# Re-timing of the first-pass self-term evacuation and of the split of the input rows in a six-pass, hand-synchronised graph-network kernel

A Trainium2 kernel in raw Bass, reviewed for correctness before it was run.

## The reference

~~~python
import numpy as np
import jax
import jax.numpy as jnp
def _softmax(x, axis=-1):
    return jax.nn.softmax(x, axis=axis)
def _gelu(x):
    return jax.nn.gelu(x, approximate=True)
def _silu(x):
    return jax.nn.silu(x)
def _sigmoid(x):
    return jax.nn.sigmoid(x)
def _layernorm(x, axis=-1, eps=1e-05):
    m = jnp.mean(x, axis=axis, keepdims=True)
    v = jnp.var(x, axis=axis, keepdims=True)
    return (x - m) / jnp.sqrt(v + eps)
def _scatter_add(tgt, idx, src, axis=0):
    return tgt.at[idx].add(src)
def _segment_sum(src, seg, n):
    return jax.ops.segment_sum(src, seg, n)
kernel_name = 'mk_adj_resnorm_d4_adj_r2_22e05a'
def setup_inputs(seed: int=0):
    np.random.seed(seed)
    _w = jnp.asarray
    def _rec_inputs():
        import jax
        import jax.numpy as jnp
        _gk = jax.random.key(seed)
        x = -0.0005207 + 1.001 * jax.random.normal(jax.random.fold_in(_gk, 1), (4096, 128), jnp.float32)
        _w = (1.0 + jnp.arange(4096, dtype=jnp.float32)) ** (-0.5)
        _w = _w / _w.mean()
        _pij = jnp.clip(0.000976562 * _w[:, None] * _w[None, :], 0.0, 1.0)
        _a = jax.random.uniform(jax.random.fold_in(_gk, 2), (4096, 4096)) < _pij
        _a = jnp.logical_or(_a, jnp.eye(4096, dtype=bool))
        _af = _a.astype(jnp.float32)
        _af = _af * jax.random.uniform(jax.random.fold_in(_gk, 3), (4096, 4096), jnp.float32, 0.05, 1)
        adj = _af
        return (x, adj)
    x, adj = _rec_inputs()
    def _L0_gnn_setup():
        import jax, jax.numpy as jnp
        import numpy as np
        key = jax.random.key(seed)
        k1, k2, k3, k4 = jax.random.split(key, 4)
        n, in_dim, out_dim = (8192, 128, 128)
        h = jax.random.normal(k1, (n, in_dim), dtype=jnp.float32)
        adj = jax.random.uniform(k2, (n, n), dtype=jnp.float32)
        W_self = jax.random.normal(k3, (in_dim, out_dim), dtype=jnp.float32) * (1.0 / np.sqrt(in_dim))
        W_neigh = jax.random.normal(k4, (in_dim, out_dim), dtype=jnp.float32) * (1.0 / np.sqrt(in_dim))
        return {'h': h, 'adj': adj, 'W_self': W_self, 'W_neigh': W_neigh}
    _L0_gnn_all = _L0_gnn_setup()
    _L0_gnn_in = {k: v for k, v in _L0_gnn_all.items() if k in ('W_self', 'W_neigh')}
    del _L0_gnn_all
    def _L1_gnn_setup():
        import jax, jax.numpy as jnp
        import numpy as np
        N = 8192
        F_IN = 128
        F_OUT = 128
        key = jax.random.key(seed)
        k1, k2, k3, k4 = jax.random.split(key, 4)
        features = jax.random.normal(k1, (N, F_IN), dtype=jnp.float32)
        adj = jax.random.uniform(k2, (N, N), dtype=jnp.float32)
        kernel = jax.random.normal(k3, (F_IN, F_OUT), dtype=jnp.float32) * 0.02
        bias = jax.random.normal(k4, (F_OUT,), dtype=jnp.float32) * 0.02
        return {'features': features, 'adj': adj, 'kernel': kernel, 'bias': bias}
    _L1_gnn_all = _L1_gnn_setup()
    _L1_gnn_in = {k: v for k, v in _L1_gnn_all.items() if k in ('kernel', 'bias')}
    del _L1_gnn_all
    def _L2_gnn_setup():
        import jax, jax.numpy as jnp
        import numpy as np
        N = 4096
        D = 128
        key = jax.random.key(seed)
        kx, ka, kw1, kw2 = jax.random.split(key, 4)
        x = jax.random.normal(kx, (N, D), dtype=jnp.float32)
        A = jax.random.uniform(ka, (N, N), dtype=jnp.float32)
        s = 0.05
        W1 = jax.random.normal(kw1, (D, D), dtype=jnp.float32) * s
        b1 = jnp.zeros((D,), dtype=jnp.float32)
        W2 = jax.random.normal(kw2, (D, D), dtype=jnp.float32) * s
        b2 = jnp.zeros((D,), dtype=jnp.float32)
        return {'x': x, 'A': A, 'W1': W1, 'b1': b1, 'W2': W2, 'b2': b2}
    _L2_gnn_all = _L2_gnn_setup()
    _L2_gnn_in = {k: v for k, v in _L2_gnn_all.items() if k in ('W1', 'b1', 'W2', 'b2')}
    del _L2_gnn_all
    def _L3_gnn_setup():
        import jax, jax.numpy as jnp
        import numpy as np
        N = 8192
        U = 128
        AVG_DEGREE = 32
        key = jax.random.key(seed)
        kx, ka, kw = jax.random.split(key, 3)
        x = jax.random.normal(kx, (N, U), dtype=jnp.float32)
        adj = (jax.random.uniform(ka, (N, N)) < AVG_DEGREE / N).astype(jnp.float32)
        W = jax.random.normal(kw, (U, U), dtype=jnp.float32) * 0.05
        b = jnp.zeros((U,), dtype=jnp.float32)
        return {'x': x, 'adj': adj, 'W': W, 'b': b}
    _L3_gnn_all = _L3_gnn_setup()
    _L3_gnn_in = {k: v for k, v in _L3_gnn_all.items() if k in ('W', 'b')}
    del _L3_gnn_all
    return {'x': x, 'adj': adj, 'L0_gnn_W_self': _L0_gnn_in['W_self'], 'L0_gnn_W_neigh': _L0_gnn_in['W_neigh'], 'L1_gnn_kernel': _L1_gnn_in['kernel'], 'L1_gnn_bias': _L1_gnn_in['bias'], 'L2_gnn_W1': _L2_gnn_in['W1'], 'L2_gnn_b1': _L2_gnn_in['b1'], 'L2_gnn_W2': _L2_gnn_in['W2'], 'L2_gnn_b2': _L2_gnn_in['b2'], 'L3_gnn_W': _L3_gnn_in['W'], 'L3_gnn_b': _L3_gnn_in['b']}
def reference(x, adj, L0_gnn_W_self, L0_gnn_W_neigh, L1_gnn_kernel, L1_gnn_bias, L2_gnn_W1, L2_gnn_b1, L2_gnn_W2, L2_gnn_b2, L3_gnn_W, L3_gnn_b):
    import jax
    import jax.numpy as jnp
    def _L0_gnn_ref(h, adj, W_self, W_neigh):
        import jax, jax.numpy as jnp
        import numpy as np
        deg = jnp.clip(jnp.sum(adj, axis=1, keepdims=True), 1.0)
        h_neigh = adj @ h / deg
        return h @ W_self + h_neigh @ W_neigh
    def _L1_gnn_ref(features, adj, kernel, bias):
        import jax, jax.numpy as jnp
        import numpy as np
        N = 8192
        F_IN = 128
        F_OUT = 128
        xw = features @ kernel
        out = adj @ xw
        return jax.nn.relu(out + bias)
    def _L2_gnn_ref(x, A, W1, b1, W2, b2):
        import jax, jax.numpy as jnp
        import numpy as np
        N = 4096
        D = 128
        h = jax.nn.relu(jnp.matmul(A, jnp.matmul(x, W1)) + b1)
        h = jax.nn.relu(jnp.matmul(A, jnp.matmul(h, W2)) + b2)
        return h
    def _L3_gnn_ref(x, adj, W, b):
        import jax, jax.numpy as jnp
        import numpy as np
        N = 8192
        U = 128
        AVG_DEGREE = 32
        adj = jax.lax.stop_gradient(adj)
        neigh1 = adj @ x
        x1 = jax.nn.swish(neigh1 @ W + b)
        neigh2 = adj @ x1
        x2 = jax.nn.swish(neigh2 @ W + b)
        return x2
    x = _layernorm(x + _L0_gnn_ref(x, adj, L0_gnn_W_self, L0_gnn_W_neigh), axis=-1)
    x = _layernorm(x + _L1_gnn_ref(x, adj, L1_gnn_kernel, L1_gnn_bias), axis=-1)
    x = _layernorm(x + _L2_gnn_ref(x, adj, L2_gnn_W1, L2_gnn_b1, L2_gnn_W2, L2_gnn_b2), axis=-1)
    x = _layernorm(x + _L3_gnn_ref(x, adj, L3_gnn_W, L3_gnn_b), axis=-1)
    return x
_drawn_inputs = setup_inputs
def setup_inputs(seed=0):
    import zlib
    import numpy as np
    out = dict(_drawn_inputs(seed))
    spreads = {'L2_gnn_b1': (0.0, 0.1), 'L2_gnn_b2': (0.0, 0.1), 'L3_gnn_b': (0.0, 0.1)}
    factors = {}
    for name, (base, spread) in spreads.items():
        noise = np.random.default_rng([zlib.crc32(name.encode()), seed]).standard_normal(out[name].shape)
        drawn = base * np.exp(spread * noise) if base else spread * noise
        out[name] = jnp.asarray(drawn.astype(out[name].dtype))
    for name, factor in factors.items():
        out[name] = (out[name] * factor).astype(out[name].dtype)
    return out
~~~

## The kernel before

This version deadlocked:

~~~text
DeadlockException: Deadlock detected!
simulate(): machine quiescent with 15 timeline(s) still parked — deadlock:
  core 0 I-10001: parked on SemWait { wait: SyncWait { sync_type: semaphore, id: 114, ant_name: Some("raw_loaded6"), wait_mode: sem_ge_imm, wait_value: Some(48), wait_reg: None }, receive_overhead_ns: 11 }
  core 0 I-109: parked on SemWait { wait: SyncWait { sync_type: semaphore, id: 126, ant_name: Some("f_done"), wait_mode: sem_ge_imm, wait_value: Some(15), wait_reg: None }, receive_overhead_ns: 0 }
  core 0 I-12060: parked on SemWait { wait: SyncWait { sync_type: semaphore, id: 143, ant_name: Some("var_ready"), wait_mode: sem_ge_imm, wait_value: Some(1), wait_reg: None }, receive_overhead_ns: 35 }
  core 0 I-12062: parked on DeviceAcquire { device: Engine { engine: Pool, component: WAIT_STAGE }, role: OTHER, parts: DeviceParts { mask: 65535, mode: 0 } }
  core 0 I-12064: parked on DeviceAcquire { device: Engine { engine: Pool, component: WAIT_STAGE }, role: OTHER, parts: DeviceParts { mask: 65535, mode: 0 } }
  core 0 I-12066: parked on DeviceAcquire { device: Engine { engine: Pool, component: WAIT_STAGE }, role: OTHER, parts: DeviceParts { mask: 65535, mode: 0 } }
  core 0 I-12068: parked on DeviceAcquire { device: Engine { engine: Pool, component: WAIT_STAGE }, role: OTHER, parts: DeviceParts { mask: 65535, mode: 0 } }
[cut]
~~~

~~~python
import concourse.bass as bass
from concourse import mybir
from contextlib import ExitStack
def kernel_body(
    nc: bass.Bass,
    adj_tiles: bass.AP,
    x_blocks: bass.AP,
    x_t: bass.AP,
    W_self: bass.AP,
    W_neigh: bass.AP,
    L1_kernel: bass.AP,
    L1_bias: bass.AP,
    W1: bass.AP,
    b1: bass.AP,
    W2: bass.AP,
    b2: bass.AP,
    L3_W: bass.AP,
    L3_b: bass.AP,
    out: bass.AP,
):
    fp32 = mybir.dt.float32
    fp32r = mybir.dt.float32r
    ALU = mybir.AluOpType
    ACT = mybir.ActivationFunctionType
    P = 128
    D = x_t.shape[0]
    N = x_t.shape[1]
    CHUNKS, TILES = adj_tiles.shape[0], adj_tiles.shape[1]
    CW = N // CHUNKS
    BPC = CW // P
    BPT = 2
    TW = BPT * CW
    PASSES = 6
    LAST = PASSES - 1
    RAW = 8
    SPLIT = 8
    BANKS = 6
    EPS = 1e-5
    NORM = [0, 1, 3, 5]
    FIRST_ORDER = (
        [(0, i, q, False) for q in range(8) for i in (0, 1)]
        + [(0, 2, q, False) for q in range(8)]
        + [(0, 3, 3, False), (0, 3, 4, False), (0, 3, 5, False), (0, 3, 0, True), (0, 3, 6, False), (0, 3, 1, True),
           (0, 3, 7, False), (0, 3, 2, True)]
        + [(0, 4, 4, False), (0, 4, 0, True), (0, 4, 5, False), (0, 4, 1, True), (0, 4, 6, False), (0, 4, 2, True),
           (0, 4, 7, False), (0, 4, 3, True)]
        + [(0, 5, 5, False), (0, 5, 0, True), (0, 5, 1, True), (0, 5, 6, False), (0, 5, 2, True), (0, 5, 3, True),
           (0, 5, 7, False), (0, 5, 4, True)]
        + [(0, 6, 6, False), (0, 6, 0, True), (0, 6, 1, True), (0, 6, 2, True), (0, 6, 7, False), (0, 6, 3, True),
           (0, 6, 4, True), (0, 6, 5, True)]
        + [(0, 7, 7, False), (0, 7, 0, True), (0, 7, 1, True), (1, 2, 2, False), (0, 7, 2, True), (0, 7, 3, True),
           (1, 3, 3, False), (0, 7, 4, True), (0, 7, 5, True), (1, 4, 4, False), (0, 7, 6, True)]
    )
    NEXT_ORDER = (
        [(0, 1, 1, False), (0, 2, 1, False), (0, 5, 5, False), (0, 5, 6, False), (0, 5, 7, False)]
        + [(0, 0, 0, False), (0, 6, 6, False), (0, 1, 0, False), (0, 6, 7, False), (0, 2, 0, False), (0, 7, 7, False)]
        + [(0, i, q, True) for i in range(3, 7) for q in range(i)]
        + [(0, 7, 0, True), (0, 7, 1, True), (1, 2, 2, False), (0, 7, 2, True), (0, 7, 3, True), (1, 3, 3, False),
           (0, 7, 4, True), (0, 7, 5, True), (1, 4, 4, False), (0, 7, 6, True)]
    )
    def chunk(p, i):
        return i if p % 2 == 0 else CHUNKS - 1 - i
    STEPS = [(s + ahead, chunk(s + ahead, i), chunk(s + ahead, q), h, early and s < LAST, s == 0 and not early
              and ahead == 0)
             for s in range(PASSES) for ahead, i, q, early in (FIRST_ORDER if s == 0 else NEXT_ORDER)
             if s + ahead < PASSES for h in range(2)]
    TOTAL = len(STEPS)
    BEGUN = {}
    ENDED = {}
    SPLIT_NO = {}
    EARLY_NO = {}
    DEG_NO = {}
    BANK = {}
    BEFORE = {}
    FINISH = []
    last_of = {}
    for g, (p, r, k, h, e, whole) in enumerate(STEPS):
        last_of[p, r] = g
    free = [(b, None) for b in range(BANKS)]
    for g, (p, r, k, h, e, whole) in enumerate(STEPS):
        if p == 0:
            DEG_NO[g] = len(DEG_NO)
        if not whole:
            SPLIT_NO[g] = len(SPLIT_NO)
        if e:
            EARLY_NO[g] = len(EARLY_NO)
        for key in [(p, r)] + [(p + 1, r)] * e:
            if key not in BANK:
                BANK[key], BEFORE[key] = free.pop(0)
                BEGUN[key] = (g, key[0] - p)
            if last_of[key] == g:
                ENDED[key] = g
                free.append((BANK[key], key))
                FINISH.append(key)
    FINISH_NO = {key: m for m, key in enumerate(FINISH)}
    SPLIT_STEP = list(SPLIT_NO)
    DEG_LAST = {r: [g for g in DEG_NO if STEPS[g][1] == r][-1] for r in range(CHUNKS)}
    RESIDUAL_FROM = max(g for g in DEG_NO) + 1
    DEG_FIRST = {r: [g for g in DEG_NO if STEPS[g][1] == r][0] for r in range(CHUNKS)}
    DEG_ROWS_AT = 1
    Z_AT = 3
    SUM_AT = 8
    RDEG_AT = 8
    BIAS_AT = 9
    SILU_AT = 10
    NORM_AT = 11
    OP_HI_AT = 12
    OP_AT = 13
    TAIL = 14
    X_SPLIT_AT = 34
    ROWS_STEP = [6, 14] + [ENDED[0, r - 1] + 11 for r in range(2, CHUNKS)]
    ctx = ExitStack()
    with ctx:
        def sb(name, shape, dt=fp32):
            return ctx.enter_context(nc.sbuf_tensor(name, shape, dt))
        def pb(name, shape):
            return ctx.enter_context(nc.psum_tensor(name, shape, fp32))
        def sem(name):
            return ctx.enter_context(nc.semaphore(name))
        op_hi = sb("op_hi", [P, 2, N], fp32r)
        op_lo = sb("op_lo", [P, 2, N], fp32r)
        x_rows = sb("x_rows", [P, N])
        raw = sb("raw", [P, RAW, TW])
        adj_hi = sb("adj_hi", [P, SPLIT, TW], fp32r)
        adj_lo = sb("adj_lo", [P, SPLIT, TW], fp32r)
        deg_part = sb("deg_part", [P, 2, TW])
        deg_sum = sb("deg_sum", [P, CW])
        w_res = sb("w_res", [P, D])
        w_neigh = sb("w_neigh", [P, D])
        w_l1 = sb("w_l1", [P, D])
        w_1 = sb("w_1", [P, D])
        w_2 = sb("w_2", [P, D])
        w_3 = sb("w_3", [P, D])
        b_l1 = sb("b_l1", [P, D])
        b_1 = sb("b_1", [P, D])
        b_2 = sb("b_2", [P, D])
        b_3 = sb("b_3", [P, D])
        ident = sb("ident", [P, P])
        ones = sb("ones", [P, 1])
        minus_half = sb("minus_half", [P, BPC])
        xt = sb("xt", [P, CW])
        t_agg = sb("t_agg", [P, 2, CW])
        t_y = sb("t_y", [P, 2, CW])
        t_x = sb("t_x", [P, CW])
        t_aux = sb("t_aux", [P, CW])
        rdeg = sb("rdeg", [P, BPC])
        stats = sb("stats", [P, 2, BPC, 6])
        moments = sb("moments", [P, 2, BPC, 2])
        var_eps = sb("var_eps", [P, 2, BPC])
        rstd = sb("rstd", [P, 2, BPC])
        shift = sb("shift", [P, 2, BPC])
        acc = pb("acc", [P, BANKS, CW])
        z_rows = pb("z_rows", [P, 2, CW])
        WEIGHTS = [(w_res[:], W_self), (w_neigh[:], W_neigh), (w_l1[:], L1_kernel), (w_1[:], W1), (w_2[:], W2),
                   (w_3[:], L3_W), (b_l1[:], L1_bias.rearrange("d o -> (d o)").partition_broadcast(P)),
                   (b_1[:], b1.rearrange("d o -> (d o)").partition_broadcast(P)),
                   (b_2[:], b2.rearrange("d o -> (d o)").partition_broadcast(P)),
                   (b_3[:], L3_b.partition_broadcast(P))]
        W_OF = [w_neigh, w_l1, w_1, w_2, w_3, w_3]
        B_OF = [None, b_l1, b_1, b_2, b_3, b_3]
        x_loaded = [sem(f"x_loaded{k}") for k in range(CHUNKS)]
        raw_loaded = [sem(f"raw_loaded{s}") for s in range(RAW)]
        w_loaded = sem("w_loaded")
        xt_loaded = sem("xt_loaded")
        stored = sem("stored")
        ident_zeroed = sem("ident_zeroed")
        ident_ready = sem("ident_ready")
        ones_ready = sem("ones_ready")
        half_ready = sem("half_ready")
        w_res_ready = sem("w_res_ready")
        hi_ready = sem("hi_ready")
        lo_ready = sem("lo_ready")
        f_done = sem("f_done")
        e_done = sem("e_done")
        deg_step = sem("deg_step")
        deg_ready = sem("deg_ready")
        rows_done = sem("rows_done")
        rows_out = sem("rows_out")
        agg_out = sem("agg_out")
        deg_rows_done = sem("deg_rows_done")
        z_done = sem("z_done")
        deg_clip = sem("deg_clip")
        rdeg_ready = sem("rdeg_ready")
        res_ready = sem("res_ready")
        zb_ready = sem("zb_ready")
        silu_ready = sem("silu_ready")
        y_ready = sem("y_ready")
        stats_ready = sem("stats_ready")
        moments_ready = sem("moments_ready")
        var_ready = sem("var_ready")
        rstd_ready = sem("rstd_ready")
        shift_ready = sem("shift_ready")
        edge_norm_ready = sem("edge_norm_ready")
        norm_ready = sem("norm_ready")
        op_hi_ready = sem("op_hi_ready")
        op_ready = sem("op_ready")
        block = ctx.enter_context(nc.Block())
        def cols(t, c):
            return t[:, c * CW:(c + 1) * CW]
        def op_cols(t, p, c):
            return t[:, p % 2, c * CW:(c + 1) * CW]
        def op_block(t, p, j):
            return t[:, p % 2, j * P:(j + 1) * P]
        def rows4(t):
            return t.rearrange("p (b d) -> p b d", b=BPC)
        def norm_no(m):
            return NORM.index(m // CHUNKS) * CHUNKS + m % CHUNKS
        def op_no(p, k):
            return k if p == 0 else CHUNKS + FINISH_NO[p - 1, k]
        def wait_raw(eng, g):
            eng.wait_ge(raw_loaded[g % RAW], 16 * (g // RAW + 1))
        def wait_split_used(eng, s):
            g = SPLIT_STEP[s]
            if g in EARLY_NO:
                eng.wait_ge(e_done, EARLY_NO[g] + 1)
            else:
                eng.wait_ge(f_done, g + 1)
        @block.sync
        def _(sp):
            def load_x(k):
                sp.dma_start(cols(x_rows, k), cols(x_blocks, k)).then_inc(x_loaded[k], 16)
            for g, (p, r, k, h, e, whole) in enumerate(STEPS):
                if g % 4 == 0 and g // 4 < CHUNKS:
                    load_x(g // 4)
                if g >= RAW:
                    before = g - RAW
                    if STEPS[before][5]:
                        sp.wait_ge(f_done, before + 1)
                    else:
                        sp.wait_ge(lo_ready, SPLIT_NO[before] + 1)
                    if before in DEG_NO:
                        sp.wait_ge(deg_step, DEG_NO[before] + 1)
                sp.dma_start(raw[:, g % RAW, :], adj_tiles[r, 2 * k + h]).then_inc(raw_loaded[g % RAW], 16)
        @block.tensor
        def _(pe):
            def begin(key, g):
                first = BEGUN[key][0] == g
                if first and BEFORE[key] is not None:
                    pe.wait_ge(agg_out, FINISH_NO[BEFORE[key]] + 1)
                return first
            def whole_step(g, p, r, k, h):
                first, ends = begin((p, r), g), ENDED[p, r] == g
                bank = acc[:, BANK[p, r], :]
                pe.wait_ge(x_loaded[k], 16)
                wait_raw(pe, g)
                for b in range(BPT):
                    j = k * BPC + h * BPT + b
                    last = nc.tensor.matmul(bank, x_rows[:, j * P:(j + 1) * P], raw[:, g % RAW, b * CW:(b + 1) * CW],
                                            start=first and b == 0, stop=ends and b == BPT - 1)
                last.then_inc(f_done, 1)
            def split_step(g, p, r, k, h, done):
                first, ends = begin((p, r), g), ENDED[p, r] == g
                bank = acc[:, BANK[p, r], :]
                s = SPLIT_NO[g]
                pe.wait_ge(op_ready, op_no(p, k) + 1)
                pe.wait_ge(hi_ready, s + 1)
                for b in range(BPT):
                    j = k * BPC + h * BPT + b
                    a_hi = adj_hi[:, s % SPLIT, b * CW:(b + 1) * CW]
                    nc.tensor.matmul(bank, op_block(op_hi, p, j), a_hi, start=first and b == 0, stop=False)
                    nc.tensor.matmul(bank, op_block(op_lo, p, j), a_hi, start=False, stop=False)
                pe.wait_ge(lo_ready, s + 1)
                for b in range(BPT):
                    j = k * BPC + h * BPT + b
                    last = nc.tensor.matmul(bank, op_block(op_hi, p, j), adj_lo[:, s % SPLIT, b * CW:(b + 1) * CW],
                                            start=False, stop=ends and b == BPT - 1)
                last.then_inc(done, 1)
            def rows_of_x(m):
                pe.wait_ge(w_res_ready, 1)
                pe.wait_ge(xt_loaded, 16 * (m + 1))
                if m > 0:
                    pe.wait_ge(rows_out, m)
                for b in range(BPC):
                    last = nc.tensor.matmul(z_rows[:, 1, b * D:(b + 1) * D], xt[:, b * P:(b + 1) * P], w_res[:],
                                            start=True, stop=True)
                last.then_inc(rows_done, 1)
            def degrees(m):
                pe.wait_ge(deg_ready, m + 1)
                if m > 0:
                    pe.wait_ge(y_ready, BPC * m)
                for b in range(BPC):
                    last = nc.tensor.matmul(z_rows[:, 0, b:b + 1], deg_sum[:, b * P:(b + 1) * P], ones[:], start=True,
                                            stop=True)
                last.then_inc(deg_rows_done, 1)
            def times_weight(m):
                p = FINISH[m][0]
                pe.wait_ge(agg_out, m + 1)
                bank = z_rows[:, 0 if p == 0 else m % 2, :]
                if p == 0:
                    pe.wait_ge(deg_clip, m + 1)
                elif m == CHUNKS:
                    pe.wait_ge(y_ready, BPC * CHUNKS)
                elif m == CHUNKS + 1:
                    pe.wait_ge(rows_out, CHUNKS)
                else:
                    pe.wait_ge(zb_ready, m - CHUNKS - 1)
                for b in range(BPC):
                    last = nc.tensor.matmul(bank[:, b * D:(b + 1) * D], t_agg[:, m % 2, b * P:(b + 1) * P],
                                            W_OF[p][:], start=True, stop=True)
                last.then_inc(z_done, 1)
            for g in range(0, TOTAL + 2 * Z_AT, 2):
                for m, key in enumerate(FINISH):
                    if g < TOTAL + 2 and key[0] == 0 and g - ENDED[key] == DEG_ROWS_AT:
                        degrees(m)
                    if g - ENDED[key] == Z_AT:
                        times_weight(m)
                if g in ROWS_STEP:
                    if g == ROWS_STEP[0]:
                        pe.wait_ge(ones_ready, 1)
                        pe.wait_ge(w_loaded, 16 * len(WEIGHTS))
                    rows_of_x(ROWS_STEP.index(g))
                if g >= TOTAL:
                    continue
                for v in (g, g + 1):
                    p, r, k, h, e, whole = STEPS[v]
                    if whole:
                        whole_step(v, p, r, k, h)
                    else:
                        split_step(v, p, r, k, h, f_done)
                if e:
                    for v in (g, g + 1):
                        split_step(v, p + 1, r, k, STEPS[v][3], e_done)
        @block.scalar
        def _(act):
            def split_x(k):
                act.wait_ge(x_loaded[k], 16)
                nc.scalar.copy(op_cols(op_hi, 0, k), cols(x_rows, k)).then_inc(op_hi_ready, 1)
            def sum_out(m):
                key = FINISH[m]
                act.wait_ge(f_done, ENDED[key] + 1)
                if m > 1:
                    act.wait_ge(z_done, m - 1)
                nc.scalar.copy(t_agg[:, m % 2, :], acc[:, BANK[key], :]).then_inc(agg_out, 1)
            def self_rows(m):
                act.wait_ge(rows_done, m + 1)
                if m > 0:
                    act.wait_ge(y_ready, BPC * m)
                nc.scalar.copy(t_aux[:], z_rows[:, 1, :]).then_inc(rows_out, 1)
                if m + 1 < CHUNKS:
                    xt_load(m + 1)
            def after(m, at):
                p, c = FINISH[m]
                if at == SUM_AT:
                    sum_out(m)
                if p == 0 and at == SUM_AT:
                    self_rows(m)
                if p == 4 and at == SILU_AT:
                    act.wait_ge(zb_ready, m - CHUNKS + 1)
                    if m > 4 * CHUNKS:
                        act.wait_ge(op_ready, m + CHUNKS)
                    nc.scalar.activation(t_x[:], t_y[:, m % 2, :], ACT.Silu).then_inc(silu_ready, 1)
                if p == LAST and at == SILU_AT:
                    act.wait_ge(zb_ready, m - CHUNKS + 1)
                    if m > LAST * CHUNKS:
                        act.wait_ge(y_ready, BPC * CHUNKS + m - 3 * CHUNKS)
                    nc.scalar.activation(t_aux[:], t_y[:, m % 2, :], ACT.Silu).then_inc(silu_ready, 1)
                if p in (0, LAST) and at == OP_HI_AT:
                    act.wait_ge(shift_ready, norm_no(m) % (2 * CHUNKS) + 1)
                    if p == 0 and m > 0:
                        act.wait_ge(op_ready, CHUNKS + m)
                    if m > LAST * CHUNKS:
                        act.wait_ge(stored, 16 * (m - LAST * CHUNKS))
                    for b in range(BPC):
                        blk = slice(b * D, (b + 1) * D)
                        nc.scalar.activation(t_x[:, blk], t_y[:, m % 2, blk], ACT.Identity, bias=shift[:, m % 2, b:b + 1],
                                             scale=rstd[:, m % 2, b:b + 1]).then_inc(edge_norm_ready, 1)
                if p < LAST and at == OP_HI_AT:
                    dst = op_cols(op_hi, p + 1, c)
                    if p == 0:
                        act.wait_ge(edge_norm_ready, BPC * (m + 1))
                        nc.scalar.copy(dst, t_x[:]).then_inc(op_hi_ready, 1)
                    if p in (1, 3):
                        act.wait_ge(norm_ready, BPC * (m % CHUNKS + 1 + (CHUNKS if p == 3 else 0)))
                        nc.scalar.copy(dst, cols(x_rows, c)).then_inc(op_hi_ready, 1)
                    if p == 2:
                        act.wait_ge(zb_ready, m - CHUNKS + 1)
                        nc.scalar.activation(dst, t_y[:, m % 2, :], ACT.Relu).then_inc(op_hi_ready, 1)
                    if p == 4:
                        act.wait_ge(silu_ready, m - 4 * CHUNKS + 1)
                        nc.scalar.copy(dst, t_x[:]).then_inc(op_hi_ready, 1)
                if p == LAST and at == OP_HI_AT:
                    act.wait_ge(edge_norm_ready, BPC * (m - 4 * CHUNKS + 1))
                    act.dma_start(out[c * CW:(c + 1) * CW, :].rearrange("(b p) d -> p b d", p=P),
                                  rows4(t_x[:])).then_inc(stored, 16)
            def xt_load(m):
                if m > 0:
                    act.wait_ge(rows_done, m)
                act.dma_start(xt[:], cols(x_t, FINISH[m][1])).then_inc(xt_loaded, 16)
            for dst, src in WEIGHTS[:2]:
                act.dma_start(dst, src).then_inc(w_loaded, 16)
            xt_load(0)
            for dst, src in WEIGHTS[2:]:
                act.dma_start(dst, src).then_inc(w_loaded, 16)
            for g in range(TOTAL + TAIL):
                for m, key in enumerate(FINISH):
                    after(m, g - ENDED[key])
                if g % 2 == 0 and 0 <= g - X_SPLIT_AT < 2 * CHUNKS:
                    split_x((g - X_SPLIT_AT) // 2)
                if g in SPLIT_NO:
                    s = SPLIT_NO[g]
                    wait_raw(act, g)
                    if s >= SPLIT:
                        wait_split_used(act, s - SPLIT)
                    nc.scalar.copy(adj_hi[:, s % SPLIT, :], raw[:, g % RAW, :]).then_inc(hi_ready, 1)
            act.wait_ge(stored, 16 * CHUNKS)
        @block.vector
        def _(dve):
            def split_x(k):
                dve.wait_ge(op_hi_ready, k + 1)
                nc.vector.tensor_tensor(op_cols(op_lo, 0, k), cols(x_rows, k), op_cols(op_hi, 0, k).bitcast(fp32),
                                        ALU.subtract).then_inc(op_ready, 1)
            def degree(g, r):
                wait_raw(dve, g)
                src = raw[:, g % RAW, :]
                sums = deg_part[:, r % 2, :]
                if g == DEG_FIRST[r]:
                    if r > 1:
                        dve.wait_ge(deg_ready, r - 1)
                    nc.vector.tensor_copy(sums, src).then_inc(deg_step, 1)
                else:
                    dve.wait_ge(deg_step, DEG_NO[g])
                    nc.vector.tensor_tensor(sums, sums, src, ALU.add).then_inc(deg_step, 1)
                if g == DEG_LAST[r]:
                    dve.wait_ge(deg_step, DEG_NO[g] + 1)
                    if r > 0:
                        dve.wait_ge(deg_rows_done, r)
                    nc.vector.tensor_tensor(deg_sum[:], sums[:, 0:CW], sums[:, CW:TW], ALU.add).then_inc(deg_ready, 1)
            def moments_of(m):
                v = norm_no(m)
                for b in range(BPC):
                    nc.vector.bn_stats(stats[:, m % 2, b, :], t_y[:, m % 2, b * D:(b + 1) * D]).then_inc(stats_ready, 1)
                dve.wait_ge(stats_ready, BPC * (v + 1))
                for b in range(BPC):
                    nc.vector.bn_aggr(moments[:, m % 2, b, :], stats[:, m % 2, b, :]).then_inc(moments_ready, 1)
                dve.wait_ge(moments_ready, BPC * (v + 1))
                nc.vector.tensor_scalar(var_eps[:, m % 2, :], moments[:, m % 2, :, 1], EPS, None, ALU.add).then_inc(var_ready, 1)
            def after(m, at):
                p, c = FINISH[m]
                y = t_y[:, m % 2, :]
                if p == 0 and at == RDEG_AT:
                    dve.wait_ge(deg_rows_done, m + 1)
                    nc.vector.tensor_scalar(rdeg[:], z_rows[:, 0, 0:BPC], 1.0, None, ALU.max).then_inc(deg_clip, 1)
                    dve.wait_ge(deg_clip, m + 1)
                    nc.vector.reciprocal(rdeg[:], rdeg[:]).then_inc(rdeg_ready, 1)
                if p == 0 and at == BIAS_AT:
                    dve.wait_ge(rdeg_ready, m + 1)
                    if m > 1:
                        dve.wait_ge(edge_norm_ready, BPC * (m - 1))
                    dve.wait_ge(z_done, m + 1)
                    dve.wait_ge(rows_out, m + 1)
                    for b in range(BPC):
                        blk = slice(b * D, (b + 1) * D)
                        nc.vector.scalar_tensor_tensor(out=y[:, blk], in0=z_rows[:, 0, blk], scalar=rdeg[:, b:b + 1],
                                                       in1=t_aux[:, blk], op0=ALU.mult,
                                                       op1=ALU.add).then_inc(y_ready, 1)
                    dve.wait_ge(y_ready, BPC * (m + 1))
                    moments_of(m)
                if p > 0 and at == BIAS_AT:
                    dve.wait_ge(z_done, m + 1)
                    if m > LAST * CHUNKS + 1:
                        dve.wait_ge(edge_norm_ready, BPC * (m - 4 * CHUNKS - 1))
                    nc.vector.tensor_tensor(rows4(y), rows4(z_rows[:, m % 2, :]),
                                            B_OF[p][:].unsqueeze(1).broadcast_to([P, BPC, D]),
                                            ALU.add).then_inc(zb_ready, 1)
                if p in (1, 3) and at == BIAS_AT:
                    dve.wait_ge(zb_ready, m - CHUNKS + 1)
                    if p == 1:
                        dve.wait_ge(res_ready, m - CHUNKS + 1)
                    nc.vector.scalar_tensor_tensor(out=y, in0=y, scalar=0.0, in1=cols(x_rows, c), op0=ALU.max,
                                                   op1=ALU.add).then_inc(y_ready, 1)
                    dve.wait_ge(y_ready, BPC * CHUNKS + norm_no(m) - CHUNKS + 1)
                    moments_of(m)
                if p == LAST and at == SILU_AT:
                    dve.wait_ge(silu_ready, m - 4 * CHUNKS + 1)
                    nc.vector.tensor_tensor(y, t_aux[:], cols(x_rows, c), ALU.add).then_inc(y_ready, 1)
                    dve.wait_ge(y_ready, BPC * CHUNKS + norm_no(m) - CHUNKS + 1)
                    moments_of(m)
                if p in (0, LAST) and at == NORM_AT:
                    dve.wait_ge(rstd_ready, norm_no(m) + 1)
                    nc.vector.scalar_tensor_tensor(out=shift[:, m % 2, :], in0=moments[:, m % 2, :, 0], scalar=-1.0, in1=rstd[:, m % 2, :],
                                                   op0=ALU.mult, op1=ALU.mult).then_inc(shift_ready, 1)
                if p in (1, 3) and at == NORM_AT:
                    dve.wait_ge(rstd_ready, norm_no(m) + 1)
                    for b in range(BPC):
                        nc.vector.tensor_scalar(x_rows[:, c * CW + b * D:c * CW + (b + 1) * D],
                                                y[:, b * D:(b + 1) * D], moments[:, m % 2, b, 0:1], rstd[:, m % 2, b:b + 1],
                                                ALU.subtract, ALU.mult).then_inc(norm_ready, 1)
                if p < LAST and at == OP_AT:
                    dve.wait_ge(op_hi_ready, m + CHUNKS + 1)
                    hi = op_cols(op_hi, p + 1, c).bitcast(fp32)
                    lo = op_cols(op_lo, p + 1, c)
                    if p in (1, 3):
                        nc.vector.tensor_tensor(lo, cols(x_rows, c), hi, ALU.subtract).then_inc(op_ready, 1)
                    if p == 2:
                        nc.vector.scalar_tensor_tensor(out=lo, in0=y, scalar=0.0, in1=hi, op0=ALU.max,
                                                       op1=ALU.subtract).then_inc(op_ready, 1)
                    if p in (0, 4):
                        nc.vector.tensor_tensor(lo, t_x[:], hi, ALU.subtract).then_inc(op_ready, 1)
            for g in range(TOTAL + TAIL):
                for m, key in enumerate(FINISH):
                    after(m, g - ENDED[key])
                if g == 4:
                    dve.wait_ge(ident_ready, 1)
                    dve.wait_ge(w_loaded, 16 * len(WEIGHTS))
                    nc.vector.tensor_tensor(w_res[:], w_res[:], ident[:], ALU.add).then_inc(w_res_ready, 1)
                if g % 2 == 0 and 0 <= g - X_SPLIT_AT < 2 * CHUNKS:
                    split_x((g - X_SPLIT_AT) // 2)
                if g in SPLIT_NO:
                    s = SPLIT_NO[g]
                    dve.wait_ge(hi_ready, s + 1)
                    nc.vector.tensor_tensor(adj_lo[:, s % SPLIT, :], raw[:, g % RAW, :],
                                            adj_hi[:, s % SPLIT, :].bitcast(fp32), ALU.subtract).then_inc(lo_ready, 1)
                if g in DEG_NO:
                    degree(g, STEPS[g][1])
        @block.gpsimd
        def _(pool):
            nc.gpsimd.memset(ident[:], 0.0).then_inc(ident_zeroed, 1)
            pool.wait_ge(ident_zeroed, 1)
            nc.gpsimd.affine_select(out=ident[:], in_=ident[:], compare_op=ALU.not_equal, fill=1.0, base=0,
                                    pattern=[[-1, P]], channel_multiplier=1).then_inc(ident_ready, 1)
            nc.gpsimd.memset(ones[:], 1.0).then_inc(ones_ready, 1)
            nc.gpsimd.memset(minus_half[:], -0.5).then_inc(half_ready, 1)
            pool.wait_ge(half_ready, 1)
            for m in range(len(NORM) * CHUNKS):
                if CHUNKS <= m < 2 * CHUNKS:
                    c = FINISH[m][1]
                    if m == CHUNKS:
                        pool.wait_ge(f_done, RESIDUAL_FROM)
                        pool.wait_ge(op_ready, 2 * CHUNKS)
                    nc.gpsimd.tensor_tensor(cols(x_rows, c), op_cols(op_hi, 1, c).bitcast(fp32),
                                            op_cols(op_lo, 1, c).bitcast(fp32), ALU.add).then_inc(res_ready, 1)
                pool.wait_ge(var_ready, m + 1)
                nc.gpsimd.tensor_tensor(rstd[:, m % 2, :], var_eps[:, m % 2, :], minus_half[:], ALU.pow).then_inc(rstd_ready, 1)
def kernel(x, adj, L0_gnn_W_self, L0_gnn_W_neigh, L1_gnn_kernel, L1_gnn_bias, L2_gnn_W1, L2_gnn_b1, L2_gnn_W2,
           L2_gnn_b2, L3_gnn_W, L3_gnn_b):
    import numpy as _np
    import concourse.bacc as _bacc
    from concourse import mybir as _mybir
    from concourse.bass_utils import run_bass_kernel_spmd as _run
    P, CW, BPT = 128, 512, 2
    x, adj = _np.asarray(x), _np.asarray(adj)
    n, d = x.shape
    tiles = adj.T.reshape(n // (BPT * P), BPT, P, n // CW, CW).transpose(3, 0, 2, 1, 4)
    arrays = {
        "adj_tiles": tiles.reshape(n // CW, n // (BPT * P), P, BPT * CW),
        "x_blocks": x.reshape(n // P, P, d).transpose(1, 0, 2).reshape(P, n * d // P),
        "x_t": x.T,
        "W_self": L0_gnn_W_self, "W_neigh": L0_gnn_W_neigh, "L1_kernel": L1_gnn_kernel,
        "L1_bias": _np.asarray(L1_gnn_bias).reshape(d, 1), "W1": L2_gnn_W1,
        "b1": _np.asarray(L2_gnn_b1).reshape(d, 1), "W2": L2_gnn_W2, "b2": _np.asarray(L2_gnn_b2).reshape(d, 1),
        "L3_W": L3_gnn_W, "L3_b": _np.asarray(L3_gnn_b),
    }
    arrays = {name: _np.ascontiguousarray(a) for name, a in arrays.items()}
    nc = _bacc.Bacc("TRN2", target_bir_lowering=False, num_devices=1)
    args = [nc.dram_tensor(name, a.shape, _mybir.dt.from_np(a.dtype), kind="ExternalInput").ap()
            for name, a in arrays.items()]
    args.append(nc.dram_tensor("out", (n, d), _mybir.dt.float32, kind="ExternalOutput").ap())
    kernel_body(nc, *args)
    r = _run(nc, [arrays], core_ids=[0])
    return r.results[0]["out"]
~~~

## The change

The kernel runs six adjacency products as one stream of half-chunk steps and starts each next pass early on tiles that are already loaded. The change evacuates the first chunk's `x @ (W_self + I)` rows shortly after the matmul that makes them, so that the shared PSUM bank and `xt` are free for the second chunk. It also moves the hi/lo split of the input rows earlier, so that all eight chunks are split before the first normalised chunk of pass 0 needs its place in the `op_hi_ready` and `op_ready` counts.

~~~diff
--- before.py
+++ after.py
@@ -106,9 +106,9 @@
     NORM_AT = 11
     OP_HI_AT = 12
     OP_AT = 13
     TAIL = 14
-    X_SPLIT_AT = 34
+    X_SPLIT_AT = 20
     ROWS_STEP = [6, 14] + [ENDED[0, r - 1] + 11 for r in range(2, CHUNKS)]
     ctx = ExitStack()
     with ctx:
         def sb(name, shape, dt=fp32):
@@ -341,9 +341,9 @@
             def after(m, at):
                 p, c = FINISH[m]
                 if at == SUM_AT:
                     sum_out(m)
-                if p == 0 and at == SUM_AT:
+                if p == 0 and m > 0 and at == SUM_AT:
                     self_rows(m)
                 if p == 4 and at == SILU_AT:
                     act.wait_ge(zb_ready, m - CHUNKS + 1)
                     if m > 4 * CHUNKS:
@@ -393,8 +393,10 @@
                 act.dma_start(dst, src).then_inc(w_loaded, 16)
             for g in range(TOTAL + TAIL):
                 for m, key in enumerate(FINISH):
                     after(m, g - ENDED[key])
+                if g == ROWS_STEP[0] + 2:
+                    self_rows(0)
                 if g % 2 == 0 and 0 <= g - X_SPLIT_AT < 2 * CHUNKS:
                     split_x((g - X_SPLIT_AT) // 2)
                 if g in SPLIT_NO:
                     s = SPLIT_NO[g]
~~~

## The check

The check is the build for the chip, then a run in the instruction-level simulator with its race detector on. The run must end, and the outputs must be finite and agree with the reference within bounds. The ways it can end:

A. it passes
B. a data race: two accesses to the same memory (SBUF, PSUM or DRAM) that nothing orders, a PSUM bank conflict among them
C. a semaphore race: a wait that different increments can meet, or an increment or clear that is not ordered with a wait and can change what the wait sees
D. deadlock or hang: instructions wait on each other for ever, whether the build finds the cycle, the simulator stops, or the run times out
E. NaN or inf turns up in an output or on the way
F. wrong values: finite, but they differ from the reference by more than the check allows
G. a read of memory that was never written or still holds another tile's data, or an access out of bounds
H. the build refuses the kernel: no space, an operand or instruction that the hardware rules do not allow, or a check of the builder such as low-precision accumulation
I. the chip stops the program with an error

## The review, before the run

The sizes are CHUNKS=8, CW=512, BPC=4 and TOTAL=134+4·78+72=518. Pass 0 ends its rows at steps 29, 31, 47, 63, 79, 95, 111 and 133. Pass 1 ends at 145, 149, 153, 161, 169, 179, 191 and 211, and passes 2 to 4 repeat that pattern.

**The old stop.** SP was parked on `f_done` 15 because PE at step 14 ran `rows_of_x(1)`, which waits for `rows_out` 1. ACT gave that only at step 37. Now `self_rows(0)` runs at ACT step 8 and needs `rows_done` 1 from PE step 6. That needs `w_res_ready` from DVE step 4 and weight DMAs queued before the loop. `rows_of_x(1)` then gets `rows_out` 1, and `xt_load(1)` supplies `xt_loaded` 32. The guard `m > 0` keeps each `self_rows` to one call.

**Order of the split counts.** `op_no(0,k)=k`, so all eight splits must precede m=0. ACT splits at 20..34 and its m=0 copy is at 41. DVE splits at 20..34 and its m=0 `op_lo` is at 42. Counts 1..8 and then 9 line up. With 34, DVE at 42 would have waited for `op_hi_ready` 9 while ACT at 43 waited for `op_ready` 9. `x_loaded[7]` is issued at SP step 28, which needs `f_done` 20 and DVE through step 19. There is no cycle.

**Deadlock elsewhere (least trusted).** With PE held at step G, RAW=8 and SPLIT=8 let ACT and DVE reach `after` at step G+8.
- `times_weight` at end+3 needs ACT and DVE at end+8, which is G+5.
- At PE step 32, `times_weight(0)` needs step 37 work and `degrees(1)` needs `y_ready` 4 from DVE 38. Raw tiles through 39 are available with `f_done` 32.
- Bank reuse waits for `agg_out` at end+8 and begins no earlier than end+1. Among the tightest are (1,1) at 146 against 153 and (2,3) at 162 against 169.
- Operand waits need DVE at end+13. The tightest are chunk 4 at 168 against 174 and chunk 5 at 160 against 166. Chunk 7 at 144 needs 146.
- `rows_of_x(m)` for m≥2 is at end(m-1)+11 and its release is at end(m-1)+8.

**`t_aux`.** ACT writes chunk 0 at step 8 and DVE reads it at 38 behind `rows_out` 1. `self_rows(1)` overwrites only after `y_ready` 4.

**`z_rows`.** Bank 1 holds `rows_of_x(1)` from step 14 until ACT 39. No other matmul uses bank 1 in pass 0, and `times_weight(9)` waits for `rows_out` 8. Bank 0 alternates degrees and products behind `deg_clip` and `y_ready`, and later passes use `zb_ready, m - CHUNKS - 1`.

**`raw`, `adj_hi`, `adj_lo`.** SP waits for `f_done` or `lo_ready`, plus `deg_step`. ACT waits for `e_done` or `f_done` of the step eight splits earlier.

**`op_hi`, `op_lo`, `x_rows`.** A half is overwritten only after `f_done` passes the older pass. Pool rewrites `x_rows` after `f_done` 134 and `op_ready` 16, past all whole-step reads and both engines' splits.

**`t_y`, `t_x`, `rstd`, `shift`.** Two-deep reuse is covered by `edge_norm_ready` or by DVE's earlier `op_hi_ready` wait. `t_x` is covered by `op_ready`, by `stored`, or by `shift_ready`, which follows DVE's last read.

**Semaphores.** Each compute semaphore has one incrementing engine. `w_loaded` is waited only at its total of 160. `xt_loaded`, `stored` and each `raw_loaded` slot have one DMA in flight.

**Build and memory.** No new kind of instruction or allocation appears, and the previous version reached simulation. SBUF is about 206 KiB per partition. PSUM is six `acc` banks plus two.

**Values.** Each row receives all eight k chunks in each pass. The residual is rebuilt from hi+lo, the degree is clipped at 1, and biased variance plus EPS matches the reference. The three-product split should keep nearly fp32 accuracy. The bound is not shown, so some doubt remains.

Chances: A 80%, B 6%, C 2%, D 6%, E 1%, F 3%, G 1%, H 1%, I 0%.

Forecast: A

## The result

The version passed the check.

## Why

The earlier version shows what the first half of the change had to repair. Its log parks one instruction on `f_done` 15 and another on `raw_loaded6` 48. The code supplies the rest, since the printed log is cut.

**The `z_rows` bank 1 handshake.** `ROWS_STEP` begins `[6, 14]`. On PE, `rows_of_x(1)` stands before the matmuls of step 14 and waits for `xt_loaded` 32 and then, with `pe.wait_ge(rows_out, m)`, for 1. Both come from `self_rows(0)`. On ACT, the old `self_rows(0)` stood at step 29+8=37, behind `sum_out(0)`, which waits for `f_done` 30. PE therefore stopped with `f_done` at 14 and ACT could never reach the increment. SP at step 22 wants `f_done` 15 and tile 22 is slot 6 at count 48, which matches both parked waits.

The new `if g == ROWS_STEP[0] + 2:` puts `self_rows(0)` at ACT step 8. It needs only `rows_done` 1 from PE step 6. That step depends on DVE step 4 and on weight DMAs queued before the loop. `xt_load(m + 1)` inside it then supplies `xt_loaded` 32. The `m > 0` guard keeps the call single, so `rows_out` still counts one per chunk.

**The split counts.** `op_no(0, k)` is `k`, and the first normalised chunk is `CHUNKS + 0`, so all eight splits must come first on both engines. They now sit at steps 20 to 34. ACT's copy for m=0 is at 41 and DVE's `op_lo` at 42, so these are the ninth increments.

With 34, ACT would have made its m=0 copy after four splits and one more split at 42, leaving `op_hi_ready` at 6. Next in its order, at 43, ACT waits for `shift_ready` 2 and then for `op_ready` 9. DVE at 42 waits for `op_hi_ready` 9 before it gives `shift_ready` 2, and has raised `op_ready` to 4. Each would hold what the other needs, so moving `self_rows(0)` alone would have met a second deadlock (not run).

**Limits on the new places.** An `X_SPLIT_AT` of 4 would put `split_x(7)` at step 18. SP issues `x_loaded[7]` only after passing step 27. At step 26 it wants `deg_step` 19, which DVE gives after its split at 18, so that would hang (not run). Above 26 the m=0 copy would overtake a split in the count. On ACT, `self_rows(0)` must also stay ahead of `split_x(6)` at step 32: with PE stopped at 14, SP stops at 22, and `x_loaded[6]` is issued at 24.

**Earlier write of `t_aux`.** ACT writes it at step 8 and DVE reads it at 38 behind `dve.wait_ge(rows_out, m + 1)`. The next writer, `self_rows(1)`, waits for `y_ready` 4. Without that wait, chunk 1 could replace chunk 0's rows before the add.

**Bank 1 itself.** `rows_of_x` writes four column blocks, each with `start=True`. By the Trainium skill's "PSUM — Partial Sum Buffer", such a start clears status bits and not data, so the earlier blocks survive. `times_weight(9)`, the first product into bank 1, waits for `rows_out` 8.

**Not settled.** No run of either half of the change alone is shown. The size of the numerical margin is not shown. The pass shows that the remaining waits complete, but it does not show how much slack each has.

## On a chip

By the Trainium skill's "ScalarE: Activation LUTs", `Silu` on the chip comes from a fitted table that is not exact in fp32, so the error against the bound is open there. How the chip rounds fp32 to `fp32r`, and how exact `ALU.pow` is on GpSimd, nothing shown tells.

## The review in hindsight

The review was right, and two steps decided it. It placed `rows_of_x(1)` at PE step 14 against the old release at ACT step 37, then checked that step 8 needs nothing beyond PE step 6.

It did not stop at the stop the log shows. It counted `op_hi_ready` and `op_ready` through the eight splits and found that the old value 34 hid a second cycle at DVE 42 and ACT 43. That explains why both edits belong together.

It also checked that moving the splits earlier made no new cycle, using `x_loaded[7]` at SP step 28 with `f_done` 20. The general argument that ACT and DVE may run eight steps past a held PE closed the later passes with specific step numbers. In two places it named a wait that is not the first one met: PE at 14 meets `xt_loaded` 32 before `rows_out` 1, and ACT at 43 with the value 34 would meet `shift_ready` 2 before `op_ready` 9. Neither changes its conclusion. Its doubt about the numerical bound was fair, because the bound is not printed.

## What to carry to other kernels

When a producer on one engine waits for a buffer to be freed, place that wait and the freeing instruction in each engine's own order, and check that nothing ahead of the release needs the producer to advance. When one counting semaphore numbers several kinds of event, moving one kind means recounting which event each value stands for. After a deadlock is found, walk the same schedule past the repaired point, because a second cycle can sit behind the first; here the counts show one that the printed run had not reached.
